# A change to a kernel

A Trainium2 kernel in raw Bass. Each change is traced through the code before it is run; then its result is given, and at the end why.

## The inputs

From the reference program:

~~~python
kernel_name = 'mk_conv_seq_d1_conv_nhwc192_r4_ff4c45'
~~~

The reference program's inputs, by name, type and shape:

~~~text
x: float32 [16, 56, 56, 48]
L0_conv_norm1_g: float32 [48]
L0_conv_norm1_b: float32 [48]
L0_conv_qkv_w: float32 [48, 144]
L0_conv_qkv_b: float32 [144]
L0_conv_rpb_table: float32 [169, 6]
L0_conv_proj_w: float32 [48, 48]
L0_conv_proj_b: float32 [48]
L0_conv_norm2_g: float32 [48]
L0_conv_norm2_b: float32 [48]
L0_conv_fc1_w: float32 [48, 192]
L0_conv_fc1_b: float32 [192]
L0_conv_fc2_w: float32 [192, 48]
L0_conv_fc2_b: float32 [48]
~~~

## The kernel

This version passes the check below.

~~~python
import numpy as np
import concourse.bass as bass
from concourse import mybir
from contextlib import ExitStack
B, H, W, C = 16, 56, 56, 48
WS, SS, NH = 7, 3, 6
N = WS * WS
HD = C // NH
HID = 4 * C
NWX = W // WS
EPS = 1e-5
UW = 16
UNITS = B * (H // WS) * NWX // UW
EDGE = UNITS - UNITS // (H // WS)
TOK = UW * N
CH = 7
PT = TOK // CH
HALF = TOK // 2
PAIRS = UW // 2
G, HP = 2, 3
GP = 64
AP_ = GP + N
FULL = 128
KQ = 32
KD = HP * HD
MROW = KQ + KD
HL = 2 * C + 1
COLS = HP * N
CP = HD + 1
SX, SWT = 4096.0, 64.0
SQ = 16.0
SB = SQ * SQ
SM = 4096.0
SV = 64.0
SO = 256.0
LOGP = 8 * float(np.log(2.0))
WQ = 0
WK = FULL
WV = 2 * FULL
WF1 = WV + C
WF1B = WF1 + FULL
WP = WF1B + 2 * FULL
WCOLS = WP + C
HTOK = 4 * PT
TLAG = 3
PLAG = 5
GW = HTOK + FULL - PT
def exists(u):
    return not isinstance(u, int) or 0 <= u < UNITS
def done(u):
    return min(max(u + 1, 0), UNITS) if isinstance(u, int) else u + 1
def wait(engine, semaphore, value):
    if not (isinstance(value, int) and value <= 0):
        engine.wait_ge(semaphore, value)
def t_pair(t, slot):
    return (t - 1, slot - TLAG) if slot >= TLAG else (t - 2, slot - TLAG + PAIRS)
def v_pair(t, slot):
    return (t - 1, slot - PLAG) if slot >= PLAG else (t - 2, slot - PLAG + PAIRS)
def lin_at(t, k):
    if not isinstance(t, int):
        return 6 * t + 1 + k
    return (4 * done(t) + (min(k, 4) if exists(t + 1) else 0) + done(t - 4) + (1 if k > 4 and exists(t - 3) else 0)
            + done(t - 1) + (1 if k > 5 and exists(t) else 0))
def swin_block_kernel(nc, x, weights, gains, shifts, w2, b2, rpb, headrow_d, grow_d, maskt, ident, onescol, out):
    f32, f16 = mybir.dt.float32, mybir.dt.float16
    ALU, ACT, AX = mybir.AluOpType, mybir.ActivationFunctionType, mybir.AxisListType
    ctx = ExitStack()
    with ctx:
        def sb(name, shape, dt, within=ctx):
            return within.enter_context(nc.sbuf_tensor(name, shape, dt))
        def sem(name):
            return ctx.enter_context(nc.semaphore(name))
        xres = sb("xres", [PT, UNITS, CH * C], f32)
        nmean = sb("nmean", [PT, CH], f32)
        xc = [sb(f"xc{i}", [PT, CH, C], f32) for i in range(2)]
        sq = sb("sq", [PT, CH, C], f32)
        ssum = sb("ssum", [PT, CH], f32)
        sqsum = sb("sqsum", [PT, CH], f32)
        var = sb("var", [PT, CH], f32)
        rstd = sb("rstd", [PT, CH], f32)
        mhalf = sb("mhalf", [PT, CH], f32)
        xn = sb("xn", [PT, CH, C], f32)
        xtok = sb("xtok", [PT, CH, FULL], f16)
        wh = sb("wh", [HL, WCOLS], f16)
        wl = sb("wl", [HL, WCOLS], f16)
        w2h = sb("w2h", [128, 3, C], f16)
        w2l = sb("w2l", [128, 3, C], f16)
        b2t = sb("b2t", [PT, C], f32)
        idt = sb("idt", [FULL, FULL], f16)
        banks = [ctx.enter_context(nc.psum_tensor(f"bank{i}", [128, 512], f32)) for i in range(7)]
        psT = ctx.enter_context(nc.psum_tensor("psT", [128, 1024], f16))
        lin, sc, st, po = banks[0], banks[1:3], banks[3:5], banks[5:7]
        s_x = [sem(f"x_loaded{i}") for i in range(2)]
        s_const = sem("constants_loaded")
        s_prep = sem("weights_prepared")
        s_prep_p = sem("shift_products")
        s_link = sem("preparation_chain")
        s_sum = sem("sums_ready")
        s_mean = sem("mean_ready")
        s_xc = sem("centred")
        s_sq = sem("squared")
        s_var = sem("variance_ready")
        s_pow = sem("rstd_ready")
        s_xn = sem("normalized")
        s_xhi = sem("x_high_ready")
        s_xlo = sem("x_low_ready")
        s_xtp = sem("x_transposed")
        s_xT = sem("xT_ready")
        s_lin = sem("lin_full")
        s_linfree = sem("lin_free")
        s_high = sem("qk_high_ready")
        s_vhigh = sem("v_high_ready")
        s_sb = sem("score_operands_ready")
        s_tb = sem("tscore_operands_ready")
        s_qbh = sem("q_low_blocks_ready")
        s_s = sem("scores_full")
        s_max = sem("rowmax_ready")
        s_m16 = sem("m16_ready")
        s_mtp = sem("m_transposed")
        s_mT = sem("mT_ready")
        s_mrow = sem("m_rows_written")
        s_st = sem("tscores_full")
        s_exp = sem("probs_ready")
        s_pl = sem("probs_low_ready")
        s_pv = sem("pv_done")
        s_rsum = sem("rsum_ready")
        s_norm = sem("attention_normalized")
        s_ohi = sem("o_high_ready")
        s_olo = sem("o_low_ready")
        s_otp = sem("o_transposed")
        s_OT = sem("OT_ready")
        s_pads = sem("mlp_pads_ready")
        s_h = sem("hidden_full")
        s_g = sem("gelu_ready")
        s_gl = sem("gelu_low_ready")
        s_x1b = sem("x1_with_bias")
        s_y = sem("y_full")
        s_yo = sem("y_ready")
        s_store = [sem(f"stored{i}") for i in range(2)]
        NCONST = 16 * 14
        def x_of(u):
            return xres[:, bass.ds(u, 1), :].rearrange("p u (c n) -> p (u c) n", n=C)
        def ln_sum(dve, u):
            nc.vector.tensor_reduce(ssum[:, :], x_of(u), AX.X, ALU.add).then_inc(s_sum, 1)
        def ln_mean(dve, n):
            dve.wait_ge(s_sum, 2 * n - 1)
            nc.vector.tensor_scalar(nmean[:, :], ssum[:, :], -1.0 / C, None, ALU.mult).then_inc(s_mean, 1)
        def ln_centre(pool, u, par, n):
            wait(pool, s_xn, n - 2)
            pool.wait_ge(s_mean, n)
            nc.gpsimd.tensor_tensor(xc[par][:, :, :], x_of(u), nmean[:, :].unsqueeze(2).to_broadcast([PT, CH, C]),
                                    ALU.add).then_inc(s_xc, 1)
        def ln_square(act, par, n):
            act.wait_ge(s_xc, n)
            nc.scalar.activation(sq[:, :, :], xc[par][:, :, :], ACT.Square).then_inc(s_sq, 1)
        def ln_sum_squares(dve, n):
            dve.wait_ge(s_sq, n)
            wait(dve, s_var, n - 1)
            nc.vector.tensor_reduce(sqsum[:, :], sq[:, :, :], AX.X, ALU.add).then_inc(s_sum, 1)
        def ln_variance(dve, n):
            dve.wait_ge(s_sum, 2 * n)
            nc.vector.tensor_scalar(var[:, :], sqsum[:, :], 1.0 / C, EPS, ALU.mult, ALU.add).then_inc(s_var, 1)
        def ln_rsqrt(pool, n):
            wait(pool, s_xn, n - 1)
            pool.wait_ge(s_var, n)
            nc.gpsimd.tensor_tensor(rstd[:, :], var[:, :], mhalf[:, :], ALU.pow).then_inc(s_pow, 1)
        def ln_scale(pool, par, n):
            wait(pool, s_xlo, n - 1)
            pool.wait_ge(s_pow, n + 1)
            nc.gpsimd.tensor_tensor(xn[:, :, :], xc[par][:, :, :], rstd[:, :].unsqueeze(2).to_broadcast([PT, CH, C]),
                                    ALU.mult).then_inc(s_xn, 1)
        def ln_high(act, n):
            act.wait_ge(s_xn, n)
            wait(act, s_xtp, n - 1)
            nc.scalar.activation(xtok[:, :, 0:C], xn[:, :, :], ACT.Copy, scale=SX).then_inc(s_xhi, 1)
        def ln_low(dve, n):
            dve.wait_ge(s_xhi, n)
            nc.vector.scalar_tensor_tensor(xtok[:, :, C:2 * C], xn[:, :, :], SX, xtok[:, :, 0:C],
                                           ALU.mult, ALU.subtract).then_inc(s_xlo, 1)
        def x_transposes(pe, n):
            pe.wait_ge(s_xlo, n)
            for c in range(CH):
                i = nc.tensor.transpose(psT[:, c * PT:(c + 1) * PT], xtok[:, c, :], idt[0:PT, 0:PT])
            i.then_inc(s_xtp, 1)
        actx = ExitStack()
        ctx.enter_context(actx)
        def sba(name, shape, dt):
            return sb(name, shape, dt, actx)
        w32 = sba("w32", [HL, WCOLS], f32)
        gain = sba("gain", [2 * C, 2], f32)
        shift = sba("shift", [C, 2, HL], f32)
        w2f = sba("w2f", [128, 3, C], f32)
        rpb32 = sba("rpb32", [AP_, 2, COLS], f32)
        mask32 = sba("mask32", [AP_, 4, COLS], f32)
        bs_h = sba("bs_h", [AP_, 4, COLS], f16)
        bt_h = sba("bt_h", [AP_, 4, COLS], f16)
        bt_l = sba("bt_l", [AP_, 4, COLS], f16)
        headrow = sba("headrow", [FULL, HP], f32)
        grow = sba("grow", [FULL, G], f32)
        xT = [sba(f"xT{i}", [HL, UW, GP], f16) for i in range(2)]
        QA = [sba(f"QA{i}", [FULL, UW, N], f16) for i in range(2)]
        KA = [sba(f"KA{i}", [FULL, UW, N], f16) for i in range(2)]
        QB = [sba(f"QB{i}", [FULL, UW, N], f16) for i in range(2)]
        QAg = [sba(f"QAg{i}", [FULL, UW, G, GP], f16) for i in range(2)]
        KAh = [sba(f"KAh{i}", [FULL, HP, UW, N], f16) for i in range(2)]
        KAg = [sba(f"KAg{i}", [FULL, UW, G, GP], f16) for i in range(2)]
        QAh = [sba(f"QAh{i}", [FULL, HP, UW, N], f16) for i in range(2)]
        QBh = [sba(f"QBh{i}", [FULL, HP, UW, N], f16) for i in range(2)]
        Vh = [sba(f"Vh{i}", [AP_, 2, PAIRS, HP, G * CP], f16) for i in range(2)]
        Vl = [sba(f"Vl{i}", [AP_, 2, PAIRS, HP, G * CP], f16) for i in range(2)]
        rowmax = sba("rowmax", [AP_, UW, HP], f32)
        m16 = sba("m16", [AP_, FULL], f16)
        mT = sba("mT", [HP * UW, AP_], f16)
        p32 = [sba(f"p32_{i}", [AP_, 2, HP, N], f32) for i in range(4)]
        ph = [sba(f"ph{i}", [AP_, HP, 2, GP], f16) for i in range(4)]
        pl = [sba(f"pl{i}", [AP_, HP, 2, GP], f16) for i in range(4)]
        rsum = sba("rsum", [AP_, 2, 4 * HP * 2 * G], f32)
        on = sba("on", [AP_, PAIRS, C], f32)
        otok = sba("otok", [AP_, PAIRS, FULL], f16)
        OT = sba("OT", [HL, TOK + FULL - PT], f16)
        def v_src(w, g):
            return lin[w * GP:w * GP + N, 0:PAIRS * C].rearrange("p (a g d) -> p a g d", g=G, d=HD)[:, :, g, :]
        def v_dst(V, par, w, g):
            return V[par][g * GP:g * GP + N, w, :, :, g * CP:g * CP + HD].rearrange("p a h d -> p (a h) d")
        def attention_phase(e, step):
            for t in range(-2, TLAG):
                step(t, t % 2, False)
            with e.Fori(3, EDGE - 2, 2) as i:
                step(i, 1, False)
                step(i + 1, 0, False)
            for t in range(EDGE - 1, EDGE + 2):
                step(t, t % 2, False)
            with e.Fori(EDGE + 2, UNITS - 3, 2) as i:
                step(i, 0, True)
                step(i + 1, 1, True)
            for t in range(UNITS - 2, UNITS + 3):
                step(t, t % 2, True)
        def wrapped(u, late):
            return u >= EDGE if isinstance(u, int) else late
        block = actx.enter_context(nc.Block())
        @block.sync
        def _(sp):
            for dst, src in ((w32, weights), (gain, gains), (shift, shifts), (w2f, w2), (b2t, b2), (rpb32, rpb),
                             (mask32, maskt), (idt, ident), (headrow, headrow_d), (grow, grow_d), (Vh[0], onescol[0]),
                             (Vh[1], onescol[0]), (Vl[0], onescol[1]), (Vl[1], onescol[1])):
                sp.dma_start(dst[:], src).then_inc(s_const, 16)
            def load(u, par):
                wait(sp, s_x[par], 8 * (u - par))
                sp.dma_start(xres[:, bass.ds(u, 1), :], x[bass.ds(u, 1), :, :].rearrange("u p n -> p u n")).then_inc(s_x[par], 16)
            for u in range(3):
                load(u, u % 2)
            def step(t, par, late):
                if exists(t + 5) and not late:
                    load(t + 5, 1 - par)
                if isinstance(t, int) and t == EDGE + 1:
                    load(t + 6, par)
                if exists(t - 1):
                    sp.wait_ge(s_mT, done(t - 1))
                    sp.wait_ge(s_qbh, done(t - 1))
                    for g in range(G):
                        sp.dma_start(QBh[1 - par][MROW + g:MROW + g + 1, :, :, :].rearrange("o a w n -> o (a w) n"),
                                     mT[:, g * GP:g * GP + N]).then_inc(s_mrow, 16)
            attention_phase(sp, step)
        @block.gpsimd
        def _(pool):
            nc.gpsimd.memset(mhalf[:, :], -0.5).then_inc(s_pow, 1)
            pool.wait_ge(s_pow, 1)
            pool.wait_ge(s_prep, 1)
            def step(t, par, late):
                def low(u, p):
                    pool.wait_ge(s_exp, PAIRS * u + p + 1)
                    nc.gpsimd.tensor_tensor(pl[p % 4][:, :, :, 0:N].rearrange("p a w n -> p w a n"), p32[p % 4][:, :, :, :],
                                            ph[p % 4][:, :, :, 0:N].rearrange("p a w n -> p w a n"),
                                            ALU.subtract).then_inc(s_pl, 1)
                for s in range(PAIRS):
                    u, p = t_pair(t, s)
                    if exists(u):
                        low(u, p)
                    if exists(t + 2):
                        if s == 1:
                            ln_centre(pool, t + 2, par, t + 3)
                        if s == 3:
                            ln_rsqrt(pool, t + 3)
                        if s == 4:
                            ln_scale(pool, par, t + 3)
                    if exists(t) and s >= 5:
                        hp = s - 5
                        dst, src = QBh[par][:, hp, :, :], QB[par]
                        lo = 0
                        if hp == 0:
                            pool.wait_ge(s_linfree, lin_at(t, 0))
                            nc.gpsimd.tensor_tensor(dst[:, 0, :], src[:, 0, :], headrow[:, 0:1].to_broadcast([FULL, N]),
                                                    ALU.mult)
                            lo = 1
                        i = nc.gpsimd.tensor_scalar(dst[:, lo:UW, :].rearrange("p w n -> p (w n)"),
                                                    src[:, lo:UW, :].rearrange("p w n -> p (w n)"),
                                                    headrow[:, hp:hp + 1], 1.0, ALU.mult, ALU.mult)
                        if hp == HP - 1:
                            i.then_inc(s_qbh, 1)
            attention_phase(pool, step)
        @block.scalar
        def _(act):
            act.wait_ge(s_prep, 1)
            def step(t, par, late):
                def qk_high(j):
                    dst = (KA, QA)[j // 2][1 - par][:, 8 * (j % 2):8 * (j % 2) + 8, :].rearrange("p w n -> p (w n)")
                    act.wait_ge(s_lin, lin_at(t, j) + 1)
                    if j == 0:
                        wait(act, s_tb, 4 * done(t - 1))
                    nc.scalar.activation(dst, lin[:, 0:HALF], ACT.Copy, scale=SQ / (SX * SWT)).then_inc(s_high, 1)
                def v_high():
                    act.wait_ge(s_lin, lin_at(t, 5) + 1)
                    wait(act, s_pv, PAIRS * done(t - 2))
                    for w in range(2):
                        for g in range(G):
                            i = nc.scalar.activation(v_dst(Vh, par, w, g), v_src(w, g), ACT.Copy, scale=SV / (SX * SWT))
                    i.then_inc(s_vhigh, 1)
                def exp(u, p):
                    act.wait_ge(s_st, PAIRS * u + p + 1)
                    wait(act, s_pv, PAIRS * u + p - 3)
                    src = st[p % 2][0:AP_, 0:2 * COLS].rearrange("p (w a n) -> p w a n", w=2, n=N)
                    nc.scalar.activation(ph[p % 4][:, :, :, 0:N].rearrange("p a w n -> p w a n"), src, ACT.Exp,
                                         scale=1.0 / SB)
                    nc.scalar.activation(p32[p % 4][:, :, :, :], src, ACT.Exp, scale=1.0 / SB).then_inc(s_exp, 1)
                for s in range(PAIRS):
                    if exists(t + 1) and 1 <= s < 5:
                        qk_high(s - 1)
                    if exists(t) and s == 6:
                        v_high()
                    u, p = t_pair(t, s)
                    if exists(u):
                        exp(u, p)
                    if exists(t - 3) and s == 1:
                        act.wait_ge(s_otp, done(t - 3))
                        nc.scalar.activation(OT[:, 0:TOK].rearrange("p (w n) -> p w n", n=N),
                                             psT[0:HL, :].rearrange("p (w n) -> p w n", n=GP)[:, :, 0:N],
                                             ACT.Copy).then_inc(s_OT, 1)
                    if exists(t + 2) and s == 2:
                        ln_square(act, par, t + 3)
                    if exists(t) and s in (3, 4):
                        if s == 3:
                            wait(act, s_st, PAIRS * done(t - 2))
                        nc.scalar.activation(QAh[par][:, s - 2, :, :], QA[par][:, :, :], ACT.Copy,
                                             scale=headrow[:, s - 2:s - 1]).then_inc(s_tb, 1)
                    if exists(t + 2) and s == 6:
                        ln_high(act, t + 3)
                    if exists(t - 2) and s == 6:
                        act.wait_ge(s_norm, 2 * done(t - 2))
                        nc.scalar.activation(otok[:, :, 0:C], on[:, :, :], ACT.Copy).then_inc(s_ohi, 1)
                    if exists(t + 2) and s == 7:
                        act.wait_ge(s_xtp, done(t + 2))
                        nc.scalar.activation(xT[par][:, :, 0:N], psT[0:HL, 0:TOK].rearrange("p (w n) -> p w n", n=N),
                                             ACT.Copy).then_inc(s_xT, 1)
            attention_phase(act, step)
        @block.tensor
        def _(pe):
            pe.wait_ge(s_const, NCONST)
            nc.tensor.matmul(banks[0][0:HL, 0:WF1], shift[:, 0, :], w32[0:C, 0:WF1], start=True, stop=True).then_inc(s_prep_p, 1)
            nc.tensor.matmul(banks[1][0:HL, 0:WP - WF1], shift[:, 1, :], w32[0:C, WF1:WP], start=True, stop=True)\
              .then_inc(s_prep_p, 1)
            pe.wait_ge(s_prep, 1)
            def step(t, par, late):
                def lin_free(k):
                    wait(pe, s_linfree, lin_at(t, k))
                def qk_piece(j):
                    col = (WK, WQ)[j // 2]
                    if j == 0:
                        pe.wait_ge(s_xT, done(t + 1))
                    lin_free(j)
                    tok = xT[1 - par][:, 8 * (j % 2):8 * (j % 2) + 8, 0:N]
                    nc.tensor.matmul(lin[:, 0:HALF], wh[:, col:col + FULL], tok, start=True, stop=False)
                    nc.tensor.matmul(lin[:, 0:HALF], wl[:, col:col + FULL], tok, start=False, stop=True).then_inc(s_lin, 1)
                def v_piece():
                    lin_free(5)
                    for p in range(PAIRS):
                        tok = xT[par][:, 2 * p:2 * p + 2, :].rearrange("p w n -> p (w n)")
                        dst = lin[:, p * C:(p + 1) * C]
                        nc.tensor.matmul(dst, tok, wh[:, WV:WV + C], start=True, stop=False)
                        i = nc.tensor.matmul(dst, tok, wl[:, WV:WV + C], start=False, stop=True)
                    i.then_inc(s_lin, 1)
                def bias_pair(bank, table, in_last_strip, p, start):
                    kind = 2 * in_last_strip
                    if p % 4 == 3:
                        src = table[:, kind:kind + 2, :]
                    else:
                        src = table[:, kind:kind + 1, :].to_broadcast([AP_, 2, COLS])
                    nc.tensor.matmul(bank[:, 0:2 * COLS].rearrange("p (w n) -> p w n", w=2), idt[0:AP_, :], src,
                                     start=start, stop=False, skip_group_check=True)
                def scores(p):
                    bank = sc[p % 2]
                    if p == 0:
                        pe.wait_ge(s_sb, done(t))
                    wait(pe, s_max, PAIRS * t + p - 1)
                    bias_pair(bank, bs_h, wrapped(t, late), p, True)
                    for w in range(2):
                        i = nc.tensor.matmul(bank[:, w * COLS:(w + 1) * COLS],
                                             QAg[par][:, 2 * p + w, :, :].rearrange("p g n -> p (g n)"),
                                             KAh[par][:, :, 2 * p + w, :], start=False, stop=True, skip_group_check=True)
                    i.then_inc(s_s, 1)
                def t_scores(u, upar, p):
                    bank = st[p % 2]
                    if p == 0:
                        pe.wait_ge(s_tb, 4 * done(u))
                        pe.wait_ge(s_mrow, 16 * G * done(u))
                    wait(pe, s_exp, PAIRS * u + p - 1)
                    bias_pair(bank, bt_h, wrapped(u, late), p, True)
                    bias_pair(bank, bt_l, wrapped(u, late), p, False)
                    for w in range(2):
                        for q in (QAh, QBh):
                            i = nc.tensor.matmul(bank[:, w * COLS:(w + 1) * COLS],
                                                 KAg[upar][:, 2 * p + w, :, :].rearrange("p g n -> p (g n)"),
                                                 q[upar][:, :, 2 * p + w, :], start=False, stop=True, skip_group_check=True)
                    i.then_inc(s_st, 1)
                def pv(u, upar, p):
                    pe.wait_ge(s_pl, PAIRS * u + p + 1)
                    if p == 0:
                        pe.wait_ge(s_linfree, lin_at(t, 0))
                    if p % 4 == 0:
                        wait(pe, s_norm, 2 * (u - 1) + p // 4 + 1)
                    for hp in range(HP):
                        at = (p % 4 * HP + hp) * 2 * G * CP
                        dst = po[p // 4][:, at:at + 2 * G * CP].rearrange("p (w n) -> p w n", w=2)
                        for k, (pr, v) in enumerate(((ph, Vh), (ph, Vl), (pl, Vh))):
                            i = nc.tensor.matmul(dst, pr[p % 4][:, hp, :, :].rearrange("p w n -> p (w n)"),
                                                 v[upar][:, :, p, hp, :], start=(k == 0), stop=(k == 2))
                    i.then_inc(s_pv, 1)
                for s in range(PAIRS):
                    if exists(t):
                        scores(s)
                    u, p = t_pair(t, s)
                    if exists(u):
                        t_scores(u, 1 - par if s >= TLAG else par, p)
                    if exists(t - 1) and s == 0:
                        pe.wait_ge(s_m16, done(t - 1))
                        pe.wait_ge(s_xT, done(t + 1))
                        nc.tensor.transpose(psT[:, 0:AP_], m16[:, :], idt[0:AP_, 0:AP_]).then_inc(s_mtp, 1)
                    if exists(t - 3) and s == 1:
                        pe.wait_ge(s_olo, done(t - 3))
                        pe.wait_ge(s_mT, done(t - 1))
                        for k in range(PAIRS):
                            i = nc.tensor.transpose(psT[:, k * FULL:k * FULL + AP_], otok[:, k, :], idt[0:AP_, 0:AP_])
                        i.then_inc(s_otp, 1)
                    u, p = v_pair(t, s)
                    if exists(u):
                        pv(u, 1 - par if s >= PLAG else par, p)
                    if exists(t + 1) and s < 4:
                        qk_piece(s)
                    if exists(t - 3) and s == 4:
                        pe.wait_ge(s_OT, done(t - 3))
                        lin_free(4)
                        for c in range(CH):
                            tok = OT[:, c * PT:c * PT + FULL]
                            dst = lin[:, c * C:(c + 1) * C]
                            nc.tensor.matmul(dst, tok, wh[:, WP:WP + C], start=True, stop=False)
                            i = nc.tensor.matmul(dst, tok, wl[:, WP:WP + C], start=False, stop=True)
                        i.then_inc(s_lin, 1)
                    if exists(t) and s == 5:
                        v_piece()
                    if exists(t + 2) and s == 7:
                        wait(pe, s_mT, done(t - 1))
                        wait(pe, s_OT, done(t - 3))
                        x_transposes(pe, t + 3)
            attention_phase(pe, step)
        @block.vector
        def _(dve):
            chain = [0]
            def link(i):
                chain[0] += 1
                i.then_inc(s_link, 1)
                dve.wait_ge(s_link, chain[0])
            for k in (*QAg, *KAg):
                nc.vector.memset(k[:, :, :, :], 0.0)
            for k in xT:
                nc.vector.memset(k[:, :, :], 0.0)
            nc.vector.memset(xtok[:, :, 2 * C:HL], SX)
            nc.vector.memset(xtok[:, :, HL:FULL], 0.0)
            nc.vector.memset(otok[:, :, 2 * C:HL], SO)
            nc.vector.memset(otok[:, :, HL:FULL], 0.0)
            nc.vector.memset(on[:, :, :], 0.0)
            nc.vector.memset(OT[:, TOK:TOK + FULL - PT], 0.0)
            for k in (*ph, *pl):
                nc.vector.memset(k[:, :, :, N:GP], 1.0)
            nc.vector.memset(m16[:, :], 0.0)
            dve.wait_ge(s_const, NCONST)
            dve.wait_ge(s_prep_p, 2)
            row = w32[2 * C:HL, :]
            link(nc.vector.tensor_tensor(row[:, 0:WF1], row[:, 0:WF1], banks[0][2 * C:HL, 0:WF1], ALU.add))
            link(nc.vector.tensor_tensor(row[:, WF1:WP], row[:, WF1:WP], banks[1][2 * C:HL, 0:WP - WF1], ALU.add))
            link(nc.vector.tensor_scalar(w32[0:2 * C, 0:WF1], w32[0:2 * C, 0:WF1], gain[:, 0:1], None, ALU.mult))
            link(nc.vector.tensor_scalar(w32[0:2 * C, WF1:WP], w32[0:2 * C, WF1:WP], gain[:, 1:2], None, ALU.mult))
            link(nc.vector.tensor_scalar(w32[:, WQ:WQ + FULL], w32[:, WQ:WQ + FULL], float(HD ** -0.5), None, ALU.mult))
            link(nc.vector.tensor_scalar(wh[:, :], w32[:, :], SWT, None, ALU.mult))
            link(nc.vector.scalar_tensor_tensor(wl[:, :], w32[:, :], SWT, wh[:, :], ALU.mult, ALU.subtract))
            link(nc.vector.tensor_scalar(w2h[:, :, :], w2f[:, :, :], SWT, None, ALU.mult))
            f = "p a n -> p (a n)"
            link(nc.vector.scalar_tensor_tensor(w2l[:, :, :].rearrange(f), w2f[:, :, :].rearrange(f), SWT,
                                                w2h[:, :, :].rearrange(f), ALU.mult, ALU.subtract))
            for k, (hi, lo) in enumerate(((bs_h, None), (bt_h, bt_l))):
                for a in range(4):
                    both = p32[a][:, 0, :, :].rearrange(f)
                    link(nc.vector.tensor_tensor(both, mask32[:, a, :], rpb32[:, k, :], ALU.add))
                    link(nc.vector.tensor_scalar(hi[:, a, :], both, SB, None, ALU.mult))
                    if lo is not None:
                        link(nc.vector.scalar_tensor_tensor(lo[:, a, :], both, SB, hi[:, a, :], ALU.mult, ALU.subtract))
            nc.vector.memset(rowmax[:, :, :], 0.0).then_inc(s_prep, 1)
            flat = "p w n -> p (w n)"
            def step(t, par, late):
                new = 1 - par
                def k_low(j):
                    dve.wait_ge(s_high, 4 * done(t) + j + 1)
                    part = KA[new][GP:FULL, 8 * j:8 * j + 8, :].rearrange(flat)
                    nc.vector.scalar_tensor_tensor(part, lin[GP:FULL, 0:HALF], SQ / (SX * SWT), part,
                                                   ALU.mult, ALU.subtract).then_inc(s_linfree, 1)
                def q_low(j):
                    dve.wait_ge(s_high, 4 * done(t) + j + 3)
                    if j == 0:
                        wait(dve, s_qbh, done(t - 1))
                    nc.vector.scalar_tensor_tensor(QB[new][:, 8 * j:8 * j + 8, :].rearrange(flat), lin[:, 0:HALF],
                                                   SQ / (SX * SWT), QA[new][:, 8 * j:8 * j + 8, :].rearrange(flat),
                                                   ALU.mult, ALU.subtract).then_inc(s_linfree, 1)
                def v_low():
                    dve.wait_ge(s_vhigh, done(t))
                    for w in range(2):
                        for g in range(G):
                            i = nc.vector.scalar_tensor_tensor(v_dst(Vl, par, w, g), v_src(w, g), SV / (SX * SWT),
                                                               v_dst(Vh, par, w, g), ALU.mult, ALU.subtract)
                    i.then_inc(s_linfree, 1)
                def blocks(dst, src, rows, k):
                    return nc.vector.tensor_scalar(dst, src[:, :, :], rows[:, k:k + 1], None, ALU.mult)
                def rmax(p):
                    dve.wait_ge(s_s, PAIRS * t + p + 1)
                    if p == 0:
                        wait(dve, s_m16, done(t - 1))
                    nc.vector.tensor_reduce(rowmax[:, 2 * p:2 * p + 2, :],
                                            sc[p % 2][0:AP_, 0:2 * COLS].rearrange("p (a n) -> p a n", n=N),
                                            AX.X, ALU.max).then_inc(s_max, 1)
                def invert_sums(b):
                    dve.wait_ge(s_pv, PAIRS * (t - 2) + 4 * b + 4)
                    sums = po[b][0:AP_, 0:4 * HP * 2 * G * CP].rearrange("p (a d) -> p a d", d=CP)[:, :, HD]
                    nc.vector.reciprocal(rsum[:, b, :], sums).then_inc(s_rsum, 1)
                def normalize(b):
                    dve.wait_ge(s_rsum, 2 * (t - 2) + b + 1)
                    for w in range(2):
                        r = slice(w * GP, w * GP + N)
                        o = po[b][r, 0:4 * HP * 2 * G * CP].rearrange("p (a w g d) -> p a w g d", w=2, g=G, d=CP)[:, :, w, :, :]
                        dst = on[r, 4 * b:4 * b + 4, :].rearrange("p a (h g d) -> p (a h) g d", g=G, d=HD)
                        rs = rsum[r, b, :].rearrange("p (a w g) -> p a w g", w=2, g=G)[:, :, w, :]
                        i = nc.vector.tensor_tensor(dst, o[:, :, :, 0:HD], rs.unsqueeze(3).to_broadcast([N, 4 * HP, G, HD]),
                                                    ALU.mult)
                    i.then_inc(s_norm, 1)
                for s in range(PAIRS):
                    if exists(t + 2) and s == 0:
                        dve.wait_ge(s_x[par], 8 * (t + 2 - par) + 16)
                        ln_sum(dve, t + 2)
                    if exists(t + 2) and s == 3:
                        ln_sum_squares(dve, t + 3)
                    if exists(t - 2) and s in (2, 6):
                        invert_sums(s // 4)
                    if exists(t):
                        rmax(s)
                    if exists(t + 2) and s == 0:
                        ln_mean(dve, t + 3)
                    if exists(t + 2) and s == 3:
                        ln_variance(dve, t + 3)
                    if exists(t + 1):
                        if s == 1 or s == 2:
                            k_low(s - 1)
                        if s == 3 or s == 4:
                            q_low(s - 3)
                        if s == 3:
                            dve.wait_ge(s_linfree, lin_at(t, 1) + 1)
                            for hp in (0, 1):
                                blocks(KAh[new][:, hp, :, :], KA[new], headrow, hp)
                        if s == 4:
                            blocks(KAh[new][:, 2, :, :], KA[new], headrow, 2)
                            dve.wait_ge(s_high, 4 * done(t + 1))
                            for g in range(G):
                                i = blocks(QAg[new][:, :, g, 0:N], QA[new], grow, g)
                            i.then_inc(s_sb, 1)
                    if exists(t - 1) and s == 0:
                        dve.wait_ge(s_mtp, done(t - 1))
                        wait(dve, s_mrow, 16 * G * done(t - 2))
                        nc.vector.tensor_copy(mT[:, :], psT[0:HP * UW, 0:AP_]).then_inc(s_mT, 1)
                    if exists(t - 2) and s == 2:
                        normalize(0)
                    if exists(t - 3) and s == 5:
                        dve.wait_ge(s_lin, lin_at(t, 4) + 1)
                        y = lin[0:PT, 0:CH * C].rearrange("p (c n) -> p c n", n=C)
                        nc.vector.scalar_tensor_tensor(x_of(t - 3), y, 1.0 / (SO * SWT), x_of(t - 3),
                                                       ALU.mult, ALU.add).then_inc(s_linfree, 1)
                    if exists(t) and s == 5:
                        wait(dve, s_st, PAIRS * done(t - 2))
                        for g in range(G):
                            i = blocks(KAg[par][:, :, g, 0:N], KA[par], grow, g)
                        i.then_inc(s_tb, 1)
                    if exists(t - 2) and s == 6:
                        normalize(1)
                    if exists(t) and s == 6:
                        blocks(QAh[par][:, 0, :, :], QA[par], headrow, 0).then_inc(s_tb, 1)
                    if exists(t + 2) and s == 7:
                        ln_low(dve, t + 3)
                    if exists(t) and s == 7:
                        v_low()
                    if exists(t) and s == 7:
                        dve.wait_ge(s_max, PAIRS * done(t))
                        nc.vector.tensor_scalar(m16[:, 0:HP * UW].rearrange("p (a w) -> p a w", a=HP),
                                                rowmax[:, :, :].rearrange("p w a -> p a w"), -1.0 / SM, LOGP * SB / SM,
                                                ALU.mult, ALU.add).then_inc(s_m16, 1)
                    if exists(t - 2) and s == 7:
                        dve.wait_ge(s_ohi, done(t - 2))
                        nc.vector.tensor_tensor(otok[:, :, C:2 * C], on[:, :, :], otok[:, :, 0:C],
                                                ALU.subtract).then_inc(s_olo, 1)
            attention_phase(dve, step)
        actx.close()
        hT = [sb(f"hT{i}", [HL, TOK], f16) for i in range(2)]
        gel = sb("gel", [128, 3, HTOK], f32)
        gh = [sb(f"gh{i}", [128, 3, GW], f16) for i in range(2)]
        gl = [sb(f"gl{i}", [128, 3, GW], f16) for i in range(2)]
        ybuf = [sb(f"ybuf{i}", [PT, CH * C], f32) for i in range(2)]
        def mlp_phase(e, step):
            for t in range(-4, 3):
                step(t, t % 2)
            with e.Fori(3, UNITS - 6, 2) as i:
                step(i, 1)
                step(i + 1, 0)
            for t in range(UNITS - 5, UNITS + 1):
                step(t, t % 2)
        block = ctx.enter_context(nc.Block())
        @block.sync
        def _(sp):
            def step(t, par):
                if exists(t - 1):
                    sp.wait_ge(s_yo, done(t - 1))
                    sp.dma_start(out[bass.ds(t - 1, 1), :, :].rearrange("u p n -> p (u n)"),
                                 ybuf[1 - par][:, :]).then_inc(s_store[1 - par], 16)
            mlp_phase(sp, step)
            for par in range(2):
                sp.wait_ge(s_store[par], 16 * UNITS // 2)
        @block.gpsimd
        def _(pool):
            def step(t, par):
                n = t + 5 + UNITS
                if exists(t + 4):
                    ln_centre(pool, t + 4, par, n)
                if exists(t + 3):
                    ln_rsqrt(pool, n - 1)
                    ln_scale(pool, 1 - par, n - 1)
                if exists(t + 4):
                    nc.gpsimd.tensor_tensor(x_of(t + 4), x_of(t + 4), b2t[:, :].unsqueeze(1).to_broadcast([PT, CH, C]),
                                            ALU.add).then_inc(s_x1b, 1)
            mlp_phase(pool, step)
        @block.scalar
        def _(act):
            def step(t, par):
                def gelu(k):
                    act.wait_ge(s_h, 3 * t + k + 1)
                    wait(act, s_gl, 3 * (t - 1) + k + 1)
                    hb = banks[3 * par + k]
                    cols = HTOK if k == 0 else 3 * PT
                    if k == 0:
                        wait(act, s_y, t - 1)
                    for dst in (gh[par], gel):
                        i = nc.scalar.activation(dst[:, k, 0:cols], hb[:, 0:cols], ACT.Gelu, scale=1.0 / (SX * SWT))
                        if k == 2:
                            i = nc.scalar.activation(dst[0:64, k, cols:HTOK], hb[0:64, cols:HTOK], ACT.Gelu,
                                                     scale=1.0 / (SX * SWT))
                    i.then_inc(s_g, 1)
                n = t + 5 + UNITS
                if isinstance(t, int) and t == 0:
                    act.wait_ge(s_pads, 1)
                if exists(t + 2):
                    ln_high(act, n - 2)
                if exists(t):
                    gelu(0)
                if exists(t + 1):
                    act.wait_ge(s_xtp, n - 3)
                    nc.scalar.activation(hT[1 - par][:, :], psT[0:HL, 0:TOK], ACT.Copy).then_inc(s_xT, 1)
                if exists(t):
                    gelu(1)
                if exists(t + 4):
                    ln_square(act, par, n)
                if exists(t):
                    gelu(2)
            mlp_phase(act, step)
        @block.tensor
        def _(pe):
            def step(t, par):
                if exists(t):
                    pe.wait_ge(s_xT, t + 1 + UNITS)
                    wait(pe, s_g, 3 * (t - 1))
                    for k in range(2):
                        lo, hi = (0, HTOK) if k == 0 else (HTOK, TOK)
                        dst = banks[3 * par + k][:, 0:hi - lo]
                        nc.tensor.matmul(dst, wh[:, WF1:WF1 + FULL], hT[par][:, lo:hi], start=True, stop=False)
                        nc.tensor.matmul(dst, wl[:, WF1:WF1 + FULL], hT[par][:, lo:hi], start=False, stop=True).then_inc(s_h, 1)
                    for k in range(2):
                        lo, hi = (0, HTOK) if k == 0 else (HTOK, TOK)
                        col = WF1B + k * FULL
                        for m, wt in enumerate((wh, wl)):
                            i = nc.tensor.matmul(banks[3 * par + 2][:, 0:hi - lo], wt[:, col:col + FULL], hT[par][:, lo:hi],
                                                 start=(k == 0 and m == 0), stop=(k == 1 and m == 1), skip_group_check=True)
                    i.then_inc(s_h, 1)
                if exists(t - 1):
                    pe.wait_ge(s_gl, 3 * t)
                    wait(pe, s_yo, t - 1)
                    for c in range(CH):
                        k, at = c // 4, (c % 4) * PT
                        dst = banks[6][:, c * C:(c + 1) * C]
                        terms = [(a[1 - par], r, wt, j) for r, j in ((k, 0), (2, 1 + k))
                                 for a, wt in ((gh, w2h), (gh, w2l), (gl, w2h))]
                        for m, (a, r, wt, j) in enumerate(terms):
                            i = nc.tensor.matmul(dst, a[:, r, at:at + FULL], wt[:, j, :], start=(m == 0), stop=(m == 5))
                    i.then_inc(s_y, 1)
                if exists(t + 2):
                    pe.wait_ge(s_xT, t + 2 + UNITS)
                    x_transposes(pe, t + 3 + UNITS)
            mlp_phase(pe, step)
        @block.vector
        def _(dve):
            nc.vector.memset(gel[64:128, 2, 3 * PT:HTOK], 0.0)
            for k in (*gh, *gl):
                i = nc.vector.memset(k[:, :, :], 0.0)
            i.then_inc(s_pads, 1)
            def step(t, par):
                def split(k):
                    dve.wait_ge(s_g, 3 * t + k + 1)
                    cols = 3 * PT if k == 1 else HTOK
                    nc.vector.tensor_tensor(gl[par][:, k, 0:cols], gel[:, k, 0:cols], gh[par][:, k, 0:cols],
                                            ALU.subtract).then_inc(s_gl, 1)
                n = t + 5 + UNITS
                if exists(t + 4):
                    ln_sum(dve, t + 4)
                    ln_mean(dve, n)
                if exists(t):
                    split(0)
                if exists(t + 2):
                    ln_low(dve, n - 2)
                if exists(t):
                    split(1)
                    split(2)
                if exists(t + 4):
                    ln_sum_squares(dve, n)
                    dve.wait_ge(s_pow, n)
                    ln_variance(dve, n)
                if exists(t - 1):
                    dve.wait_ge(s_y, done(t - 1))
                    dve.wait_ge(s_x1b, done(t - 1))
                    wait(dve, s_store[1 - par], 8 * (t - 1 - (1 - par)))
                    nc.vector.scalar_tensor_tensor(ybuf[1 - par][:, :].rearrange("p (c n) -> p c n", n=C),
                                                   banks[6][0:PT, 0:CH * C].rearrange("p (c n) -> p c n", n=C),
                                                   1.0 / SWT, x_of(t - 1), ALU.mult, ALU.add).then_inc(s_yo, 1)
            mlp_phase(dve, step)
def _windows(x):
    x = np.roll(x, (-SS, -SS), axis=(1, 2)).reshape(B, H // WS, WS, NWX, WS, C)
    x = x.transpose(1, 0, 3, 2, 4, 5).reshape(UNITS, CH, PT, C)
    return np.ascontiguousarray(x.transpose(0, 2, 1, 3)).reshape(UNITS, PT, CH * C)
def _image(y):
    y = y.reshape(UNITS, PT, CH, C).transpose(0, 2, 1, 3).reshape(H // WS, B, NWX, WS, WS, C)
    y = y.transpose(1, 0, 3, 2, 4, 5).reshape(B, H, W, C)
    return np.ascontiguousarray(np.roll(y, (SS, SS), axis=(1, 2)))
def _weights(qkv_w, qkv_b, proj_w, proj_b, fc1_w, fc1_b):
    def stack(w, b):
        return np.concatenate([w, w, b[None]], axis=0)
    qkv = stack(qkv_w, qkv_b)
    w = np.zeros((HL, WCOLS), np.float32)
    for k, at in enumerate((WQ, WK)):
        cols = qkv[:, k * C:(k + 1) * C].reshape(HL, HP, G, HD)
        for quadrant in range(4):
            c = at + quadrant * KQ
            w[:, c:c + KD] = cols[:, :, quadrant % 2, :].reshape(HL, KD)
    w[2 * C, WK + MROW:WK + MROW + G] = SM / SQ
    w[:, WV:WV + C] = qkv[:, 2 * C:3 * C]
    fc1 = stack(fc1_w, fc1_b)
    w[:, WF1:WF1 + 128] = fc1[:, 0:128]
    w[:, WF1B:WF1B + 64] = fc1[:, 128:HID]
    w[:, WF1B + FULL + 64:WF1B + 2 * FULL] = fc1[:, 128:HID]
    w[:, WP:WP + C] = stack(proj_w, proj_b)
    return w
def _position_bias(table):
    i = np.arange(N)
    r, c = i // WS, i % WS
    at = (r[:, None] - r[None, :] + WS - 1) * (2 * WS - 1) + (c[:, None] - c[None, :] + WS - 1)
    out = np.zeros((AP_, 2, HP, N), np.float32)
    for g in range(G):
        for hp in range(HP):
            m = table[:, 2 * hp + g][at]
            out[g * GP:g * GP + N, 0, hp] = m
            out[g * GP:g * GP + N, 1, hp] = m.T
    return out.reshape(AP_, 2, COLS)
def _window_mask():
    out = np.zeros((AP_, 4, HP, N), np.float32)
    i = np.arange(N)
    for kind in range(4):
        row = (i // WS >= WS - SS) if kind // 2 else np.zeros(N, bool)
        col = (i % WS >= WS - SS) if kind % 2 else np.zeros(N, bool)
        region = 2 * row + col
        m = np.where(region[:, None] != region[None, :], -100.0, 0.0)
        for g in range(G):
            out[g * GP:g * GP + N, kind] = m[:, None, :]
    return out.reshape(AP_, 4, COLS)
def kernel(**inputs):
    import concourse.bacc as bacc
    from concourse.bass_utils import run_bass_kernel_spmd
    p = {k.replace("L0_conv_", ""): np.asarray(v) for k, v in inputs.items()}
    shifts = np.zeros((C, 2, HL), np.float32)
    shifts[:, 0, 2 * C] = p["norm1_b"]
    shifts[:, 1, 2 * C] = p["norm2_b"]
    gains = np.stack([np.concatenate([p[k]] * 2) for k in ("norm1_g", "norm2_g")], axis=1)
    headrow = np.zeros((FULL, HP), np.float32)
    grow = np.zeros((FULL, G), np.float32)
    for quadrant in range(4):
        for hp in range(HP):
            headrow[quadrant * KQ + hp * HD:quadrant * KQ + (hp + 1) * HD, hp] = 1.0
        grow[quadrant * KQ:quadrant * KQ + KD, quadrant % 2] = 1.0
    for g in range(G):
        grow[MROW + g, g] = 1.0
    w2 = np.zeros((128, 3, C), np.float32)
    w2[:, 0] = p["fc2_w"][0:128]
    for k in range(2):
        w2[64 * k:64 * k + 64, 1 + k] = p["fc2_w"][128:HID]
    onescol = np.zeros((2, AP_, 2, PAIRS, HP, G, CP), np.float16)
    for g in range(G):
        onescol[0, g * GP:g * GP + N, :, :, :, g, HD] = SV / SO
    arrays = {
        "x": _windows(p["x"]),
        "weights": _weights(p["qkv_w"], p["qkv_b"], p["proj_w"], p["proj_b"], p["fc1_w"], p["fc1_b"]),
        "gains": gains,
        "shifts": shifts,
        "w2": w2,
        "b2": np.ascontiguousarray(np.broadcast_to(p["fc2_b"], (PT, C))),
        "rpb": _position_bias(p["rpb_table"]),
        "headrow": headrow,
        "grow": grow,
        "maskt": _window_mask(),
        "ident": np.eye(128, dtype=np.float16),
        "onescol": onescol.reshape(2, AP_, 2, PAIRS, HP, G * CP),
    }
    nc = bacc.Bacc("TRN2", target_bir_lowering=False, num_devices=1)
    args = [nc.dram_tensor(f"in_{k}", a.shape, mybir.dt.from_np(a.dtype), kind="ExternalInput").ap()
            for k, a in arrays.items()]
    out = nc.dram_tensor("out_y", (UNITS, PT, CH * C), mybir.dt.float32, kind="ExternalOutput").ap()
    swin_block_kernel(nc, *args, out)
    r = run_bass_kernel_spmd(nc, [{f"in_{k}": a for k, a in arrays.items()}], core_ids=[0])
    return _image(r.results[0]["out_y"])
~~~

## The check

Each version is built for the chip and then run in the instruction-level simulator with its race detector on. The run must end, and the outputs must be finite and agree with the reference within bounds. A version can fail by a data race, a semaphore race, a deadlock, NaN or inf, wrong values, a read of memory that it has not written, or a refusal by the build. The simulator fills memory that was never written with NaN and refuses most reads of bytes that still belong to an earlier tile. The race detector takes semaphore waits and drains, with what follows from them, as order. Queue order serves between TensorE's matmuls and transposes, except in the row-tile case below; on another engine it does not order a compute instruction's write after an earlier compute instruction's read, whatever the distance. It also counts as data races, when nothing orders them, two engines on one PSUM bank and 32-partition quadrant, reads included; two matmuls from different row tiles of one tiling mode into one bank and quadrant; and two Pool instructions in which different Q7 cores both read or both write the same 16 partitions, the cores being counted from each operand's start partition. A wait on an engine's compute instruction covers its earlier compute instructions. Most reads of SBUF or PSUM bytes last written under another tensor's name are refused, padding included.

## Change 1, to the kernel above

~~~diff
--- before.py
+++ after.py
@@ -96,6 +96,7 @@
         s_prep_p = sem("shift_products")
         s_link = sem("preparation_chain")
         s_sum = sem("sums_ready")
+        s_sqsum = sem("sums_of_squares_ready")
         s_mean = sem("mean_ready")
         s_xc = sem("centred")
         s_sq = sem("squared")
@@ -143,7 +144,7 @@
         def ln_sum(dve, u):
             nc.vector.tensor_reduce(ssum[:, :], x_of(u), AX.X, ALU.add).then_inc(s_sum, 1)
         def ln_mean(dve, n):
-            dve.wait_ge(s_sum, 2 * n - 1)
+            dve.wait_ge(s_sum, n)
             nc.vector.tensor_scalar(nmean[:, :], ssum[:, :], -1.0 / C, None, ALU.mult).then_inc(s_mean, 1)
         def ln_centre(pool, u, par, n):
             wait(pool, s_xn, n - 2)
@@ -156,9 +157,9 @@
         def ln_sum_squares(dve, n):
             dve.wait_ge(s_sq, n)
             wait(dve, s_var, n - 1)
-            nc.vector.tensor_reduce(sqsum[:, :], sq[:, :, :], AX.X, ALU.add).then_inc(s_sum, 1)
+            nc.vector.tensor_reduce(sqsum[:, :], sq[:, :, :], AX.X, ALU.add).then_inc(s_sqsum, 1)
         def ln_variance(dve, n):
-            dve.wait_ge(s_sum, 2 * n)
+            dve.wait_ge(s_sqsum, n)
             nc.vector.tensor_scalar(var[:, :], sqsum[:, :], 1.0 / C, EPS, ALU.mult, ALU.add).then_inc(s_var, 1)
         def ln_rsqrt(pool, n):
             wait(pool, s_xn, n - 1)
@@ -618,12 +619,12 @@
         gl = [sb(f"gl{i}", [128, 3, GW], f16) for i in range(2)]
         ybuf = [sb(f"ybuf{i}", [PT, CH * C], f32) for i in range(2)]
         def mlp_phase(e, step):
-            for t in range(-4, 3):
+            for t in range(-5, 3):
                 step(t, t % 2)
-            with e.Fori(3, UNITS - 6, 2) as i:
+            with e.Fori(3, UNITS - 8, 2) as i:
                 step(i, 1)
                 step(i + 1, 0)
-            for t in range(UNITS - 5, UNITS + 1):
+            for t in range(UNITS - 7, UNITS + 1):
                 step(t, t % 2)
         block = ctx.enter_context(nc.Block())
         @block.sync
@@ -728,15 +729,17 @@
                     nc.vector.tensor_tensor(gl[par][:, k, 0:cols], gel[:, k, 0:cols], gh[par][:, k, 0:cols],
                                             ALU.subtract).then_inc(s_gl, 1)
                 n = t + 5 + UNITS
-                if exists(t + 4):
-                    ln_sum(dve, t + 4)
-                    ln_mean(dve, n)
                 if exists(t):
                     split(0)
                 if exists(t + 2):
                     ln_low(dve, n - 2)
                 if exists(t):
                     split(1)
+                if exists(t + 5):
+                    dve.wait_ge(s_xc, n)
+                    ln_sum(dve, t + 5)
+                    ln_mean(dve, n + 1)
+                if exists(t):
                     split(2)
                 if exists(t + 4):
                     ln_sum_squares(dve, n)
~~~

### Trace

1. Hunks in the diff's order.
 - New semaphore `s_sqsum`.
 - `ln_mean` waits `s_sum >= n` instead of `2 * n - 1`; it reads `ssum` and writes `nmean`.
 - `ln_sum_squares` increments `s_sqsum`, and `ln_variance` waits `s_sqsum >= n`; buffers `sq`, `sqsum`, `var`.
 - `mlp_phase` starts at -5, loops over `Fori(3, UNITS - 8, 2)` and has its tail from `UNITS - 7`.
 - In the MLP Vector step, `ln_sum`/`ln_mean` leave the head. They run for unit t+5 between `split(1)` and `split(2)`, behind `dve.wait_ge(s_xc, n)`.

2. Semaphore counts. UNITS = 16*8*8/16 = 64. In attention `ln_sum(t+2)` pairs with n = t+3: unit 0 gives n = 1 and `s_sum` = 1; unit 63 gives n = 64 and `s_sum` = 64. `s_sqsum` runs the same way, from 1 to 64. In the MLP the first trip t = -5 has n = 64: wait `s_xc >= 64`, already supplied by attention, then `ln_sum(0)` takes `s_sum` to 65 and `ln_mean(65)` waits 65. At t = 58, n = 127: `ln_sum(63)` gives 128 and `ln_mean(128)` waits 128. Each semaphore has only Vector increments. The counts agree.

3. Loop coverage. `Fori(3, 56, 2)` gives i = 3..55, so t = 3..56, and the tail is 57..64. Parities hold: i is odd with par 1, and 57 % 2 = 1. The largest t in the loop is 56, where t+5 = 61 is a real unit. At t = -5 the sync, Pool, scalar and PE steps find no existing unit (t+4 = -1), so they issue nothing. Indices stay inside `xres`.

4. Can the new wait deadlock? At step t Vector waits `s_xc >= n`. Pool's `ln_centre(t+4, n)` needs `s_mean >= n`, given by Vector at step t-1, and `s_xn >= n-2`. The latter comes from Pool's step t-1 `ln_scale(n-2)`, which needs `s_xlo >= n-3` (Vector step t-1) and `s_pow >= n-1`, hence `s_var >= n-2` (Vector step t-2). For t = 10, n = 79: `s_mean` 79 at step 9, `s_xlo` 76 at step 9, `s_var` 77 at step 8. Everything precedes the wait, so no cycle appears.

5. `ssum` and `nmean` reuse. `ln_sum` for n+1 overwrites `ssum`, read by `ln_mean(n)`; `ln_mean(n+1)` overwrites `nmean`, read by Pool's `ln_centre(n)`. `dve.wait_ge(s_xc, n)` covers both, since the centre waited for `s_mean >= n`. The moved read of `x_of(t+5)` against Pool's bias add into the same unit: that add sits in Pool's step t+1, after `ln_centre(t+5)` with its wait `s_mean >= n+1`. Closed.

6. `sqsum` and `var`. `ln_sum_squares(n)` waits `s_var >= n-1`, so the earlier read of `sqsum` is finished. `ln_variance(n)` waits `s_sqsum >= n`, and in the MLP `s_pow >= n` covers Pool's read of `var`. The write of `var` is ordered.

7. `sq` has one copy. The scalar engine writes it in `ln_square`, whose only wait is `act.wait_ge(s_xc, n)`; Vector reads it in `ln_sum_squares`. What holds `ln_square(n+1)` behind the read by `ln_sum_squares(n)`? Before the change, Vector ran `ln_sum_squares(n)` in step t and `ln_sum`, `ln_mean(n+1)` in step t+1. The mean waited on `s_sum >= 2n+1`, which includes the square sum, and the path s_mean, s_xc, `ln_square(n+1)` carried that. In attention the order is unchanged: `ln_mean` waits on a sum issued after the previous reduction, and a wait covers the engine's earlier instructions.

8. In the new MLP order, Vector step t issues `ln_sum(t+5)`, `ln_mean(n+1)`, `split(2)`, then `ln_sum_squares(n)`. Thus `s_mean` = n+1 is reached before the reduction of `sq` for n. First trips: at t = -4, n = 65, Vector waits `s_xc >= 65`, runs `ln_sum(1)` and `ln_mean(66)`, then waits `s_sq >= 65` and reads `sq`. Pool at t = -3 runs `ln_centre(1, n=66)`, needing `s_xn >= 64` (attention's last) and `s_mean >= 66`. Scalar at t = -3 has no t+2, t+1 or t unit and goes straight to `ln_square` with n = 66: wait `s_xc >= 66`, write `sq`. No link on this chain follows the read for 65. The Pool wait on `s_var >= 65` is in `ln_rsqrt(65)`, issued after `ln_centre(66)` in the same step.

9. Does another wait close it in a middle trip? Take t = 10, n = 79: Vector reads `sq` for 79 at the end of step 10, and scalar writes for 80 in step 11. Scalar before that write: `ln_high(78)` waits `s_xn >= 78`, leading to `s_pow` 79 and `s_var` 78; `gelu(0)` waits `s_gl >= 31`, `gelu(1)` waits `s_gl >= 32`, which is `split(1)` of step 10; `s_xtp >= 77` leads to `s_xlo` 77, also in step 10 before the moved lines; `s_y >= 10` leads to `s_gl >= 30` and `s_yo >= 9`. PE's `s_h` brings only `s_g >= 30`, `s_xT` and the earlier steps' waits. `gelu(2)`, which waits `s_gl >= 33`, comes after `ln_square`, and `split(2)` itself precedes the read anyway. None covers the reduction of 79. The last pair, 127 against 128, has the same shape.

10. Does the new `s_xc >= n` help? It orders the centre of n before the mean of n+1, not Vector's later read of `sq`. The Trainium skill's architecture overview treats engines as independent unless a semaphore joins them, and unsynchronised access to one memory as a hazard. The `sq` write-after-read is therefore open.

11. Forecast: counts, bounds and the other reused buffers close. The unordered pair is the scalar write of `sq` for n+1 against Vector's reduction of `sq` for n, first met at n = 65 in the MLP prologue. The missing order is in the program whatever the timing, so the race detector should report it before any value comparison. Wrong sums of squares would be only a secondary, timing-dependent result.

Verdict before the run: it fails with a data race (chance of passing: 4 in 100).

### Result

The version failed with a data race.

~~~text
RaceCondition: Single-core race (core 0)
WRITE(sq) without proper synchronization with prior op READ(sq) which is DVE instruction #2557, but this WRITE is only synchronized with DVE instructions through #2556.
Prior Instruction I-7378 : DVE TensorReduce wait:S[variance_ready]>=64 out=[dt.float32@sqsum_set:[[7, 112], [1, 7]]] in=[dt.float32@sq_set:[[336, 112], [48, 7], [1, 48]]] op=AluOpType.add axis=AxisListType.X  update:S[sums_of_squares_ready]++1
Current Instruction I-6279 : ACT Activation wait:S[centred]>=66 out=[dt.float32@sq_set:[[336, 112], [1, 336]]] in=[dt.float32@xc1_set:[[336, 112], [1, 336]], 0, 1, 0] func=ActivationFunctionType.Square  update:S[squared]++1
~~~

## Trying a fix

Steps 7 to 9 found this. The message's ACT write waits `centred` at 66, so it is `ln_square` for n = 66; DVE #2557, waiting `variance_ready` at 64, is the reduction for 65, covered only through #2556. `ln_square` needs its own wait on `s_sqsum`.

~~~diff
--- before.py
+++ after.py
@@ -154,4 +154,5 @@
         def ln_square(act, par, n):
             act.wait_ge(s_xc, n)
+            wait(act, s_sqsum, n - 1)
             nc.scalar.activation(sq[:, :, :], xc[par][:, :, :], ACT.Square).then_inc(s_sq, 1)
         def ln_sum_squares(dve, n):
~~~

Each square now waits for the reduction that read the previous `sq`, in both phases; n = 1 skips it. The reduction for n-1 belongs to Vector's previous step, and its `split(2)` needs only the previous step's `gelu(2)`, so no cycle appears. Increments of `s_sqsum` are chained through `s_var`. `xc` stays covered, since the mean for n follows the reduction for n-2. A second hidden race is the remaining risk. Chance of passing: 91 in 100.

The patched version passed the check.

The pass confirms that the wait closes the `sq` pair without a deadlock in the simulator, and that the check found no second fault behind it; the patched version was not run on a chip. It cures the fault and keeps the early mean and centre, giving up the square's start before the previous reduction. In attention the `s_sum` chain already gave that order, so the wait is redundant there.

## Why change 1 failed

The rule is that a write over bytes that another engine reads earlier needs an order after those reads. It comes from the check's terms, and the Trainium skill's architecture overview agrees: engines run independently. Before the change, the next mean came after the reduction on Vector and carried that order to the square. On a chip, a late Vector read could sum overwritten squares; whether timing exposes it was not run.

The trace in hindsight. Step 8 decided it: it finds nothing behind the read for 65. Step 7 correctly gives the order that protected `sq` before, and recounting the middle trip of step 9, n = 79 against 80, gives the same open pair.

The patched version supports steps 2 to 6: with only the `sq` order added, the counts, loop bounds, `ssum`, `nmean`, `sqsum` and `var` met the check, and no deadlock appeared.

To carry over. When an instruction is moved ahead of a read of a reused buffer on the same engine, check whether the moved instruction's semaphore chain was what held back the next writer of that buffer on another engine.
